# A change to a kernel

A Trainium2 kernel in raw Bass. Each change is traced through the code before it is run; then its result is given, and at the end why.

## The inputs

From the reference program:

~~~python
kernel_name = 'mk_gnn_resnorm_d1_gnn_r8_6ab0a4'
_drawn_inputs = setup_inputs
def setup_inputs(seed: int=0):
    np.random.seed(seed)
    _w = jnp.asarray
    def _rec_inputs():
        import jax
        import jax.numpy as jnp
        _gk = jax.random.key(seed)
        x = -0.0005121 + 1.001 * jax.random.normal(jax.random.fold_in(_gk, 1), (6250, 64), jnp.float32)
        src = jax.random.randint(jax.random.fold_in(_gk, 2), (200000,), 0, 6250, jnp.int32)
        dst = jax.random.randint(jax.random.fold_in(_gk, 3), (200000,), 0, 6250, jnp.int32)
        _o = jnp.argsort(dst, stable=True)
        src = src[_o]
        dst = dst[_o]
        return (x, src, dst)
    x, src, dst = _rec_inputs()
    def _L0_gnn_setup():
        import jax, jax.numpy as jnp
        import numpy as np
        N_NODES = 6250
        N_EDGES = 100000
        IN_CH = 64
        HID = 128
        OUT_CH = 64
        BN_EPS = 1e-05
        key = jax.random.key(seed)
        k = jax.random.split(key, 6)
        x = jax.random.normal(k[0], (N_NODES, IN_CH), dtype=jnp.float32)
        edge_index = jax.random.randint(k[1], (2, N_EDGES), 0, N_NODES, dtype=jnp.int64)
        gamma = jnp.ones((IN_CH,), dtype=jnp.float32)
        beta = jnp.zeros((IN_CH,), dtype=jnp.float32)
        W1 = jax.random.normal(k[2], (2 * IN_CH, HID), dtype=jnp.float32) * 0.05
        b1 = jnp.zeros((HID,), dtype=jnp.float32)
        W2 = jax.random.normal(k[3], (HID, OUT_CH), dtype=jnp.float32) * 0.05
        b2 = jnp.zeros((OUT_CH,), dtype=jnp.float32)
        return {'x': x, 'edge_index': edge_index, 'gamma': gamma, 'beta': beta, 'W1': W1, 'b1': b1, 'W2': W2, 'b2': b2}
    _L0_gnn_all = _L0_gnn_setup()
    _L0_gnn_in = {k: v for k, v in _L0_gnn_all.items() if k in ('gamma', 'beta', 'W1', 'b1', 'W2', 'b2')}
    del _L0_gnn_all
    return {'x': x, 'src': src, 'dst': dst, 'L0_gnn_gamma': _L0_gnn_in['gamma'], 'L0_gnn_beta': _L0_gnn_in['beta'], 'L0_gnn_W1': _L0_gnn_in['W1'], 'L0_gnn_b1': _L0_gnn_in['b1'], 'L0_gnn_W2': _L0_gnn_in['W2'], 'L0_gnn_b2': _L0_gnn_in['b2']}
def setup_inputs(seed=0):
    import zlib
    import numpy as np
    out = dict(_drawn_inputs(seed))
    spreads = {'L0_gnn_gamma': (1.0, 0.2),
     'L0_gnn_beta': (0.0, 0.504),
     'L0_gnn_b1': (0.0, 0.1),
     'L0_gnn_b2': (0.0, 0.1)}
    factors = {}
    for name, (base, spread) in spreads.items():
        noise = np.random.default_rng([zlib.crc32(name.encode()), seed]).standard_normal(out[name].shape)
        drawn = base * np.exp(spread * noise) if base else spread * noise
        out[name] = jnp.asarray(drawn.astype(out[name].dtype))
    for name, factor in factors.items():
        out[name] = (out[name] * factor).astype(out[name].dtype)
    return out
~~~

## The kernel

This version passes the check below. Parts that the changes do not touch are left out, as marked.

~~~python
import concourse.bass as bass
import concourse.mybir as mybir
import numpy as np
from contextlib import ExitStack
def edge_conv_program(nc, x, src, dst, gamma, beta, W1, b1, W2, b2, out):
    f32, i32, bf16 = mybir.dt.float32, mybir.dt.int32, mybir.dt.bfloat16
    ALU, ACT, AX = mybir.AluOpType, mybir.ActivationFunctionType, mybir.AxisListType
    P = 128
    N, C = x.shape
    E = src.shape[0]
    HID = W1.shape[1]
    C1 = C + 1
    TG = 4
    GE = TG * P
    WI = 2
    WE = WI * GE
    SL = 42
    NPC = 3
    SR = SL * NPC
    WB = 7
    NI = -(-E // (2 * WE)) * WI
    NW = -(-(NI // WI) // WB) * WB
    NI = NW * WI
    S = NW * WE
    BASE = (0, E - S)
    TILES = S // P
    SB = 112
    NB = TILES // SB
    PN, TN = P, -(-N // P)
    LR = N - (PN - 1) * TN
    XG = -(-TN // TG)
    TH = -(-TN // 2)
    AG = -(-TH // TG)
    AU = 2 * AG - (TN % 2 if TH % TG == 1 else 0)
    AS = 4
    NOH = 14
    AHEAD = 5
    PICKED = 28
    REST = 8
    NX = 12
    NXB = 8
    LEAD = (10.5, 5.0)
    NS = 4
    LB = NW - WB
    GROUPS = [(w, w + WB) for w in range(0, LB, WB)] + [(LB, NW - 2), (NW - 2, NW - 1), (NW - 1, NW)]
    ROWS = 64 + SL
    SCALE = -(2.0 ** 112)
    EPS = 1e-5
    FAR = 1.0e6
    GT = -(-E // P)
    ND = 6
    assert C == 64 and HID == P and S <= E < 2 * S and TILES == NB * SB and 0 < LR < TN and PN * TN <= N + SL and TN == 2 * TH - 1 and NW <= P
    assert E - S >= 1 and 2 * S - E >= GE and SB % TG == 0
    total = PICKED * TN
    picked, fill, tiles = [], [], 0
    for k in range(NI):
        if tiles == (len(picked) + 1) * TN:
            picked.append(k + 1)
        want = total * max(k - 1, 0) // (NI - REST) - tiles
        fill.append(max(0, min(want, 9, (len(picked) + 1) * TN - tiles, total - tiles)))
        tiles += fill[k]
    ahead = [min(total, max(sum(fill[0:k + 1]) + AHEAD if k else 0, min(k, 2) * NOH // 2)) for k in range(NI + 1)]
    gathered = [k for k in range(NI) if k not in picked]
    ends = {w1 * WI + 2: (n, w0 % WB, w0 % WB + w1 - w0) for n, (w0, w1) in enumerate(GROUPS)}
    LAST = NI - 3
    first_step = [0] + [k + 1 for k in picked]
    assert len(picked) == PICKED and tiles == total and picked[-1] < LAST and GROUPS[-3][1] * WI + 2 == NI - 2
    assert all(ahead[k] - NOH <= sum(fill[0:k]) for k in range(NI + 1)) and all(fill[k] == 0 for k in range(2))
    def wide_rows(k):
        return k in gathered and gathered.index(k) >= NX
    def wide_slot(i):
        return (i + NX // 2) % NXB
    taken = [k for k in range(NI) if not wide_rows(k)]
    def progress(m):
        last = 8 * (len(gathered) - NX)
        step = gathered[NX] + (NI - gathered[NX]) * m / last
        return divmod(int(4 * (step - LEAD[0] + (LEAD[0] - LEAD[1]) * m / last)), 4)
    def sides(k):
        return 1 if k == 0 else 2
    def landed(g):
        return 16 * TG * sides(gathered[g])
    def wide_landed(i):
        return 16 * TG * 2 * (i // NXB + 1)
    keys_dram = nc.dram_tensor("keys_dram", [NW, 2 * WE], bf16, kind="Internal").ap()
    reset_dram = nc.dram_tensor("reset_dram", [NW, 2 * WE], bf16, kind="Internal").ap()
    a_dram = nc.dram_tensor("a_dram", [N + SL, NPC, HID], bf16, kind="Internal").ap()
    b_dram = nc.dram_tensor("b_dram", [P * TN, HID], f32, kind="Internal").ap()
    xp_dram = nc.dram_tensor("xp_dram", [N + SL, C], f32, kind="Internal").ap()
    ctx = ExitStack()
    with ctx:
        def sb(name, shape, dt=f32):
            return ctx.enter_context(nc.sbuf_tensor(name, shape, dt))
        def pb(name, shape, dt=f32):
            return ctx.enter_context(nc.psum_tensor(name, shape, dt))
        def sem(name):
            return ctx.enter_context(nc.semaphore(name))
# ... lines 97 to 216 left out
        X_PARTS = [(0, 3 * TG), (3 * TG, TH)]
        SRC_GROUPS = [(1, 3), (3, 5), (5, NB)]
        LAST_GROUPS = [(i, h) for i in range(WI) for h in range(2)]
# ... lines 220 to 263 left out
        def overlapped(ap, start, rows_, width, stride):
            return bass.AP(tensor=ap.tensor, offset=start, ap=[[stride, rows_], [1, width]])
        def unit_tiles(u):
            return min(TG, (TN + 1 - u % 2) // 2 - u // 2 * TG)
        def node_blocks(eng, body):
            with eng.Fori(0, N // P) as b:
                body(b, b * P)
            if N % P:
                body(N // P, N - P)
        def edge_tiles(eng, body):
            with eng.Fori(0, E // P) as i:
                body(i, i * P)
            if E % P:
                body(E // P, E - P)
        @block.sync
        def _(sp):
# ... lines 280 to 301 left out
            def load_src(m):
                if m > 0:
                    sp.wait_ge(node_key_ready, m)
                for h in range(2):
                    e0 = BASE[h] + picked[m] * GE
                    sp.dma_start(src_b[:, h * GE:(h + 1) * GE],
                                 src[e0:e0 + GE].rearrange("(a e) -> a e", a=1).to_broadcast([PN, GE])).then_inc(src_b_in, 16)
# ... lines 309 to 317 left out
            def load_keys(w):
                s = w % NS
                sp.dma_start(kb[0:SR, s, :], keys_dram[w:w + 1, :].to_broadcast([SR, 2 * WE])).then_inc(key_in[s], 16)
            def load_resets(w):
                s = w % NS
                pair = bass.AP(tensor=reset_dram.tensor, offset=w * 2 * WE, ap=[[WE, 2], [0, C], [1, WE]])
                sp.dma_start(rb[:, s, :], pair).then_inc(rst_in[s], 16)
# ... lines 325 to 338 left out
            for g in range(AG):
# ... lines 340 to 342 left out
                for p0, p1 in ((0, 112), (112, PN)):
                    sp.dma_start(b_table[p0:p1, t0:t1, :], b_st[g][p0:p1, :, :, :].rearrange("p t h c -> p (t h) c")[:, 0:t1 - t0, :])\
                        .then_inc(b_first if g == 0 else b_out, 16)
            sp.wait_ge(flag_ready, 1)
            windowed = sp.value_load(in_order[0:1, 0:1], min_val=0, max_val=1)
            def starts(ap, last):
                _, firsts = nc.values_load_multi_w_load_instructions(
                    ap, engines=[mybir.EngineType.SP], min_val=0, max_val=last,
                    skip_runtime_bounds_check_because="in_order is set only where every start lies in 0..last")
                return firsts
            def load_table(w):
                s = w % NS
                firsts = starts(first_a[0:1, :, w], N)
                for h in range(2):
                    sp.dma_start(aw[:, s, h, :], a_dram[bass.ds(firsts[h], SL), :, :].rearrange("n w c -> (n w) c")).then_inc(aw_in[s], 16)
            def load_window(w):
                load_keys(w)
                load_table(w)
                load_resets(w)
            def load_nodes(b):
                if b > 0:
                    sp.wait_ge(xwin_used, b)
                for h in range(2):
                    firsts = starts(first_o[0:1, h, b * WB:(b + 1) * WB], N)
                    for p in range(WB):
                        sp.dma_start(xwin[h * 64:h * 64 + SL, p, :], xp_dram[bass.ds(firsts[p], SL), :]).then_inc(xwin_in, 16)
            def store_nodes(b):
                sp.wait_ge(y_ready, b + 1)
                for w in range(b * WB, (b + 1) * WB):
                    if w > 0:
                        sp.wait_ge(y_out, 32 * w)
                    firsts = starts(first_o[0:1, :, w], N - SL)
                    for h in range(2):
                        sp.dma_start(out[bass.ds(firsts[h], SL), :], y[h * 64:h * 64 + SL, w % WB, :]).then_inc(y_out, 16)
            with sp.If(windowed == 1):
# ... lines 378 to 391 left out
                for w in range(NW):
                    sp.wait_ge(run_ready, (w + 1) * WI)
                    if w + NS < NW:
                        load_window(w + NS)
                    if segment < PICKED and (w + 1) * WI > first_step[segment - 1] - 5:
                        load_src(segment)
                        segment += 1
                    if w >= WB and w % WB == 1:
                        load_nodes(w // WB)
                    if w >= WB and w % WB == 2:
                        store_nodes(w // WB - 1)
                sp.wait_ge(y_out, 32 * LB)
# ... lines 404 to 412 left out
                def node_block(b, first):
                    sp.wait_ge(g_step, b * 6 + 2)
                    sp.dma_start(xblk[:, :], x[bass.ds(first, P), :]).then_inc(g_x_in, 16)
                    sp.wait_ge(g_y, b + 1)
                    sp.dma_start(out[bass.ds(first, P), :], yblk[:, :]).then_inc(g_out, 16)
# ... lines 418 to 420 left out
        def _(pool):
            pool.memset(ident[:, :], 0.0).then_inc(consts_ready, 1)
            pool.wait_ge(consts_ready, 1)
            pool.affine_select(out=ident[:, :], in_=ident[:, :], compare_op=ALU.not_equal, fill=1.0, base=0,
                               pattern=[[-1, P]], channel_multiplier=1).then_inc(consts_ready, 1)
            pool.iota(slot_row[:, :], pattern=[[1, SL]], base=1, channel_multiplier=0,
# ... lines 427 to 434 left out
            def gather(g):
                k = gathered[g]
                b, q = divmod(k * TG, SB)
                for t in range(TG):
                    if (g, t) in tables_at:
                        pool.wait_ge(*tables_at[g, t])
                    for h in range(sides(k)):
                        pool.indirect_dma_start(xs[:, g, t, h, :], None, x[:, :],
                                                bass.IndirectOffsetOnAxis(ap=src_ix[:, b, q + t, h:h + 1], axis=0))\
                            .then_inc(rows_in[g], 16)
            def gather_wide(i):
# ... lines 446 to 455 left out
                for t in range(TG):
                    for h in range(2):
                        step, quarter = progress(8 * i + 2 * t + h)
                        if step >= 2 and quarter == 0:
                            pool.wait_ge(rows_sb, step - 1)
                        if step >= 2 and quarter == 1:
                            pool.wait_ge(hid_sb, step + 1)
                        if step >= 2 and quarter == 2:
                            pool.wait_ge(run_ready, step)
                        if step >= 2 and quarter == 3:
                            pool.wait_ge(oh_ready, ahead[step])
                        pool.indirect_dma_start(xb[:, u, t, h, :], None, b_dram[:, :],
# ... lines 468 to 479 left out
                def scatter(p):
                    pool.indirect_dma_start(out[:, :], bass.IndirectOffsetOnAxis(ap=tail_ix[0:ROWS, p:p + 1], axis=0),
                                            y[:, p, :], None, bounds_check=nodes, oob_is_err=False).then_inc(tail_out, 16)
# ... lines 483 to 493 left out
                def edge_tile(i, first):
                    loaded = pool.to_reg(i * 48 + 48)
                    pool.wait_ge(src_ix_ready, 2)
                    pool.wait_ge(g_in, loaded)
                    for side in range(2):
                        pool.indirect_dma_start(pair[:, side, :], None, x[:, :],
                                                bass.IndirectOffsetOnAxis(ap=pair_ix[:, side:side + 1], axis=0)).then_inc(g_pair_in, 16)
                edge_tiles(pool, edge_tile)
        @block.scalar
        def _(act):
# ... lines 504 to 529 left out
            def x_hi_piece(g):
                t0, t1 = g * TG, min(TN, g * TG + TG)
                act.activation(xtab[0:PN, t0:t1, 0, :], xn[0:PN, t0:t1, :], ACT.Copy).then_inc(x_hi, 1)
# ... lines 533 to 537 left out
            def split_hi(u):
                n = unit_tiles(u)
                act.wait_ge(a_ps, u // 2 + 1)
                if u >= 2 * AS and u % 2 == 0:
                    act.wait_ge(a_out[u // 2 % AS], 32 * (u // (2 * AS)))
                act.activation(a_st[0:PN, u // 2 % AS, 0:n, u % 2, 0, :],
                               ps_a[u % 4][0:PN, 0:n * HID].rearrange("p (t c) -> p t c", c=HID), ACT.Copy).then_inc(a_hi, 1)
            def split_mid(u):
                n = unit_tiles(u)
                act.wait_ge(a_rest, u + 1)
                act.activation(a_st[0:PN, u // 2 % AS, 0:n, u % 2, 1, :],
                               ps_a[u % 4][0:PN, 0:n * HID].rearrange("p (t c) -> p t c", c=HID), ACT.Copy).then_inc(a_mid, 1)
# ... lines 550 to 566 left out
            def last_piece(n, i, h):
                act.wait_ge(last_ps, n + 1)
                act.activation(last_v[:, :, :, i, h], last_keys_ps.rearrange("p (t w) -> p t w", w=NW), ACT.Copy).then_inc(last_ready, 1)
            def node_keys(m):
                act.wait_ge(src_b_in, 32 * m + 32)
                if m > 0:
                    act.wait_ge(node_ps, m)
                act.activation(node_key, src_b, ACT.Identity, bias=node0[0:PN, :]).then_inc(node_key_ready, 1)
            def window_onehot(k):
                w, i = divmod(k, WI)
                s = w % NS
                if i == 0:
                    act.wait_ge(key_in[s], 16 * (w // NS + 1))
                act.activation(onehot[:, k % 2, :, :],
                               kb[0:SR, s, :].rearrange("p (h e) -> p h e", h=2)[:, :, i * GE:(i + 1) * GE],
                               ACT.Abs, bias=minus_key[0:SR, :]).then_inc(distance, 1)
                act.wait_ge(distance, k + 1)
                act.activation(onehot[:, k % 2, :, :], onehot[:, k % 2, :, :], ACT.Relu, bias=ones[0:SR, 0:1],
                               scale=-1.0).then_inc(onehot_ready, 1)
# ... lines 586 to 595 left out
            with act.If(windowed == 1):
                def x_mid_piece(g):
                    t0, t1 = g * TG, min(TN, g * TG + TG)
                    act.wait_ge(x_rest, g + 1)
                    act.activation(xtab[0:PN, t0:t1, 1, :], xn[0:PN, t0:t1, :], ACT.Copy).then_inc(x_mid, 1)
                def norm_square(n, c0, c1):
                    act.wait_ge(end_step, n * ND + 4)
                    if n > 0:
                        act.wait_ge(y_out, 32 * WB * min(n, LB // WB))
                    act.activation(y[:, c0:c1, :], bias2[:, c0:c1, :], ACT.Square).then_inc(end_sq, 1)
                def norm_std(n, c0, c1):
                    act.wait_ge(end_step, n * ND + 5)
                    act.activation(norm[:, 3, c0:c1], norm[:, 2, c0:c1], ACT.Sqrt, bias=eps_col[0:ROWS, :], scale=1.0 / C).then_inc(end_std, 1)
                def take_x(k):
                    act.wait_ge(x_ps, gathered.index(k) + 1)
                    act.activation(xg[:, k % 2, :], ps_x[:, :], ACT.Copy).then_inc(x_sb, 1)
                def take_picked(k):
                    act.wait_ge(segment_ps, picked.index(k) + 1)
                    act.activation(xp, ps_g[:, :, :], ACT.Copy).then_inc(x_sb, 1)
                def take_rows(j):
                    act.wait_ge(turn_ps, j + 1)
                    act.activation(rows[:, j % 2, :, 0:C], ps_mr[:, :].rearrange("p (t c) -> p t c", c=C),
                                   ACT.Copy).then_inc(rows_sb, 1)
                def hidden(k):
                    act.wait_ge(hid_ps, k + 1)
                    act.activation(hid[:, k % 2, :, :], ps_h[:, :, :], ACT.Relu, bias=bias1[:, :]).then_inc(hid_sb, 1)
                take_x(0)
                segment = 1
                for k in range(NI - 1):
                    if k + 1 in picked:
                        take_picked(k + 1)
                    if 1 <= k <= 2:
                        last_piece(2 * k - 1, *LAST_GROUPS[2 * k - 1])
                    if k >= 2:
                        take_rows(k - 2)
                    if k >= LAST:
                        window_onehot(k + 1)
                    if k + 1 in gathered and not wide_rows(k + 1):
                        take_x(k + 1)
                    hidden(k)
                    if k <= 1:
                        last_piece(2 * k, *LAST_GROUPS[2 * k])
                    if k == 0:
                        window_onehot(1)
                    if k + 2 <= LAST:
                        window_onehot(k + 2)
                    for g in range(2 * k, min(2 * k + 2, XG)):
                        x_mid_piece(g)
                    if segment < PICKED and k == first_step[segment - 1] + 1:
                        node_keys(segment)
                        segment += 1
                    if k in ends and k < NI - 2:
                        norm_square(*ends[k])
                    if k - 1 in ends:
# ... lines 650 to 661 left out
                def edge_tile(i, first):
                    act.wait_ge(g_merged, i * P + 1)
                    act.dma_start(pair_ix[:, 0:1], src[bass.ds(first, P)].rearrange("(p a) -> p a", a=1)).then_inc(g_in, 16)
                    act.dma_start(pair_ix[:, 1:2], dst[bass.ds(first, P)].rearrange("(p a) -> p a", a=1)).then_inc(g_in, 16)
                    act.dma_start(dst_row[:, :], dst[bass.ds(first, P)].rearrange("(a e) -> a e", a=1)).then_inc(g_in, 16)
                    act.wait_ge(g_x_ps, i + 1)
                    act.activation(xf, ps_x[0:C, 0:2 * P], ACT.Copy).then_inc(g_x_sb, 1)
                    act.wait_ge(g_hid_ps, i + 1)
                    act.activation(hid[:, 0, 0, 0:P], ps_h[:, 0, 0:P], ACT.Relu, bias=bias1[:, :]).then_inc(g_hid_sb, 1)
                edge_tiles(act, edge_tile)
                def node_block(b, first):
                    act.wait_ge(g_acc_ps, b + 1)
                    act.wait_ge(g_step, b * 6 + 1)
                    act.activation(acc[:, :], ps_acc[:, 0:C1], ACT.Copy).then_inc(g_acc_sb, 1)
                    act.wait_ge(g_step, b * 6 + 11)
                    act.activation(cen_sq[:, :], cen[:, :], ACT.Square, accum_out=nrm[:, 2:3]).then_inc(g_sq, 1)
                    act.wait_ge(g_sq, b + 1)
                    act.activation(nrm[:, 3:4], nrm[:, 2:3], ACT.Sqrt, bias=eps_col[:, :], scale=1.0 / C).then_inc(g_std, 1)
                node_blocks(act, node_block)
        @block.vector
        def _(dve):
            done = [0]
            def chain(ins):
                done[0] += 1
                ins.then_inc(dve_step, 1)
                dve.wait_ge(dve_step, done[0])
# ... lines 688 to 745 left out
            def split_rest(u):
                n = unit_tiles(u)
                bank = ps_a[u % 4][0:PN, 0:n * HID].rearrange("p (t c) -> p t c", c=HID)
                dve.wait_ge(a_hi, u + 1)
                dve.tensor_tensor(bank, bank, a_st[0:PN, u // 2 % AS, 0:n, u % 2, 0, :], ALU.subtract).then_inc(a_rest, 1)
            def split_lo(u):
                n = unit_tiles(u)
                bank = ps_a[u % 4][0:PN, 0:n * HID].rearrange("p (t c) -> p t c", c=HID)
                dve.wait_ge(a_mid, u + 1)
                dve.tensor_tensor(a_st[0:PN, u // 2 % AS, 0:n, u % 2, 2, :], bank, a_st[0:PN, u // 2 % AS, 0:n, u % 2, 1, :],
                                  ALU.subtract).then_inc(a_lo, 1)
            def take_src(n):
                b0, b1 = SRC_GROUPS[n]
                dve.wait_ge(src_ps, n + 2)
                dve.tensor_copy(src_ix[:, b0:b1, :, :],
                                ps_src[(n + 1) % 2][:, 0:(b1 - b0) * 2 * SB].rearrange("p (b h q) -> p b q h", h=2, q=SB))\
                    .then_inc(src_ix_ready, 1)
            dve.wait_ge(step_ready, 1)
            dve.tensor_scalar(reset[:, :, :], step[:, :, 0:WE], SCALE, None, ALU.mult).then_inc(reset_ready, 1)
            split_rest(0)
            for u in range(AU):
                if u + 1 < AU:
                    split_rest(u + 1)
                if u == 0:
                    dve.wait_ge(src_in, 32)
                    dve.tensor_copy(src_f[:, :, 1:NB, :], src_tv[0:SB, :, 1:NB, :]).then_inc(src_f_ready, 1)
                split_lo(u)
                if u in (3, 5, 7):
                    take_src((u - 3) // 2)
            for g in range(AU - AG):
                dve.wait_ge(b_ps, g + 1)
                if g >= 2:
                    dve.wait_ge(a_out[(AG + g - 2) % AS], 32 * len(range((AG + g - 2) % AS, AG, AS)))
                dve.tensor_copy(b_st[g][0:PN, 0:TG, 1, :], ps_a[(2 * (AG + g) + 1) % 4][0:PN, :].rearrange("p (t c) -> p t c", c=HID))\
                    .then_inc(b_odd, 1)
            dve.wait_ge(bias_ps, 1)
            dve.tensor_tensor(bias1[:, :], ps_bias, b1c[:, :], ALU.add).then_inc(weights_ready, 1)
            dve.wait_ge(win_in, 32)
            chain(dve.memset(first_a[:, 0, 0:1], 0))
            chain(dve.tensor_copy(first_f[:, :, :], first_a[:, :, :]))
            dve.sem_inc(firsts_ready, 1)
            chain(dve.tensor_copy(first_o[:, :, :], first_a[:, :, :]))
            chain(dve.tensor_copy(first_o[:, 1, 0:1], first_a[:, 0, NW:NW + 1]))
            chain(dve.tensor_tensor(span[:, :, :], first_f[:, :, 1:NW + 1], first_f[:, :, 0:NW], ALU.subtract))
            chain(dve.tensor_reduce(order[:, 0:1], span[:, :, :].rearrange("a h w -> a (h w)"), AX.X, ALU.max))
            chain(dve.tensor_scalar(order[:, 1:2], order[:, 0:1], -1.0, float(SL - 1), ALU.mult, ALU.add))
            chain(dve.tensor_scalar(order[:, 0:1], dst_r[0:1, 1, GE:GE + 1], -1.0, -1.0, ALU.mult, ALU.add))
            chain(dve.tensor_tensor(order[:, 2:3], order[:, 0:1], first_f[:, 0, NW:NW + 1], ALU.add))
            chain(dve.tensor_scalar(order[:, 0:1], first_f[:, 0, LB - 1:LB], -1.0, -float(SL), ALU.mult, ALU.add))
            chain(dve.tensor_tensor(order[:, 3:4], order[:, 0:1], first_f[:, 0, NW:NW + 1], ALU.add))
            chain(dve.tensor_scalar(order[:, 4:5], first_f[:, 1, LB - 1:LB], -1.0, float(N - SL), ALU.mult, ALU.add))
            dve.wait_ge(order_ps, 1)
            chain(dve.tensor_scalar(order[:, 5:6], ps_order, -1.0, None, ALU.mult))
            chain(dve.tensor_reduce(order[:, 6:7], order[:, 1:6], AX.X, ALU.min))
            dve.tensor_scalar(in_order[:, :], order[:, 6:7], 0.0, None, ALU.is_ge).then_inc(flag_ready, 1)
            chain(dve.memset(ps_acc[:, 0:GE - SL], 0.0))
            chain(dve.tensor_copy(slots_ps, slot_row[:, :]))
            dve.wait_ge(tail_ps, 1)
            chain(dve.tensor_scalar(tail_f[0:ROWS, :], ps_tail[:, 0:WB], slot0[0:ROWS, :], None, ALU.add))
            chain(dve.tensor_tensor(tail_far[0:ROWS, :], tail_f[0:ROWS, :], ps_tail[:, 1:WB + 1], ALU.is_ge))
            dve.scalar_tensor_tensor(tail_ix[0:ROWS, :], tail_far[0:ROWS, :], FAR, tail_f[0:ROWS, :], ALU.mult, ALU.add).then_inc(tail_ready, 1)
            chain(dve.tensor_copy(win_pick[:, :], win_key[:, :]))
            chain(dve.tensor_scalar(win_pick[0:1, 1:2], first_f[:, 0, NW:NW + 1], -1.0, None, ALU.add))
            dve.wait_ge(b_ps, AG)
            for h in range(2):
                chain(dve.tensor_scalar(last_r[:, h, :], dst_r[:, h, 1:WE + 1], win_pick[:, h:h + 1], None, ALU.subtract))
                dve.scalar_tensor_tensor(last_r[:, h, :], step[:, h, 1:WE + 1], 0.0, last_r[:, h, :], ALU.is_gt, ALU.mult).then_inc(last_r_ready, 1)
            dve.wait_ge(keys_out, 48)
            for s in range(AS):
                dve.wait_ge(a_out[s], 32 * len(range(s, AG, AS)))
            dve.wait_ge(flag_ready, 1)
            windowed = dve.value_load(in_order[0:1, 0:1], min_val=0, max_val=1)
            with dve.If(windowed == 1):
                def take_nodes(m):
                    dve.wait_ge(node_key_ready, m + 1)
                    if m > 0:
                        dve.wait_ge(oh_ready, m * TN)
                    dve.tensor_copy(ps_k[0:PN, :], node_key.bitcast(f32)).then_inc(node_ps, 1)
                    dve.wait_ge(node_ps, m + 1)
                def x_rest_piece(g):
                    t0, t1 = g * TG, min(TN, g * TG + TG)
                    dve.wait_ge(x_hi, g + 1)
                    dve.tensor_tensor(xn[0:PN, t0:t1, :], xn[0:PN, t0:t1, :], xtab[0:PN, t0:t1, 0, :], ALU.subtract).then_inc(x_rest, 1)
                def x_lo_piece(g):
                    t0, t1 = g * TG, min(TN, g * TG + TG)
                    dve.wait_ge(x_mid, g + 1)
                    dve.tensor_tensor(xtab[0:PN, t0:t1, 2, :], xn[0:PN, t0:t1, :], xtab[0:PN, t0:t1, 1, :], ALU.subtract).then_inc(x_lo, 1)
                def node_onehot(n):
                    if n % TN == 0:
                        take_nodes(n // TN)
                    dve.tensor_scalar(oh[0:PN, n % NOH, :], node_keys_ps, n % TN + 0.5, None, ALU.is_equal).then_inc(oh_ready, 1)
                def add_bias(n, c0, c1):
                    wn = c1 - c0
                    dve.tensor_tensor(bias2[:, c0:c1, :], acc_v[:, c0:c1, C:C1].to_broadcast([ROWS, wn, C]),
                                      b2b[0:ROWS, :].rearrange("p (a c) -> p a c", a=1).to_broadcast([ROWS, wn, C]),
                                      ALU.mult).then_inc(added, 1)
                    dve.wait_ge(added, n * 2 + 1)
                    dve.tensor_tensor(sums[:, c0:c1, :], acc_v[:, c0:c1, 0:C], bias2[:, c0:c1, :], ALU.add).then_inc(added, 1)
                def norm_sum(n, c0, c1):
                    wn = c1 - c0
                    dve.wait_ge(added, n * 2 + 2)
                    dve.wait_ge(xwin_in, 32 * WB * min(n + 1, NW // WB))
                    dve.scalar_tensor_tensor(sums[:, c0:c1, :], sums[:, c0:c1, :], 0.0, xwin[:, c0:c1, :], ALU.max, ALU.add)\
                        .then_inc(end_step, 1)
                    dve.wait_ge(end_step, n * ND + 1)
                    dve.sem_inc(xwin_used, 1)
                    dve.tensor_reduce(norm[:, 0, c0:c1], sums[:, c0:c1, :], AX.X, ALU.add).then_inc(end_step, 1)
                    dve.wait_ge(end_step, n * ND + 2)
                    dve.tensor_scalar(norm[:, 1, c0:c1], norm[:, 0, c0:c1], 1.0 / C, None, ALU.mult).then_inc(end_step, 1)
                    dve.wait_ge(end_step, n * ND + 3)
                    dve.tensor_tensor(bias2[:, c0:c1, :], sums[:, c0:c1, :],
                                      norm[:, 1, c0:c1].rearrange("p (w a) -> p w a", a=1).to_broadcast([ROWS, wn, C]),
                                      ALU.subtract).then_inc(end_step, 1)
                def norm_var(n, c0, c1):
                    dve.wait_ge(end_sq, n + 1)
                    dve.tensor_reduce(norm[:, 2, c0:c1], y[:, c0:c1, :], AX.X, ALU.add).then_inc(end_step, 1)
                def norm_scale(n, c0, c1):
                    wn = c1 - c0
                    dve.wait_ge(end_std, n + 1)
                    dve.reciprocal(norm[:, 4, c0:c1], norm[:, 3, c0:c1]).then_inc(end_step, 1)
                    dve.wait_ge(end_step, n * ND + 6)
                    dve.tensor_tensor(y[:, c0:c1, :], bias2[:, c0:c1, :],
                                      norm[:, 4, c0:c1].rearrange("p (w a) -> p w a", a=1).to_broadcast([ROWS, wn, C]),
                                      ALU.mult).then_inc(y_ready, 1)
                n = 0
                for k in range(NI + 3):
                    upto = ahead[min(k, NI)]
                    early = max(n, upto - 4)
                    if k == NI + 2:
                        dve.wait_ge(acc_ps, 1)
                    elif k >= 2:
                        dve.wait_ge(turn_ps, k - 1)
                    if k in ends:
                        add_bias(*ends[k])
                    if 2 <= k <= NI + 1:
                        if k == 2:
                            dve.wait_ge(last_ready, len(LAST_GROUPS))
                            chain(dve.memset(rows[:, :, :, C:C1], 1.0))
                        dve.tensor_tensor(pick[:, k % 2, :, :], slots_v,
                                          last_key[:, k - 2, :, :].rearrange("p t h -> p (t h)")
                                          .rearrange("p (n a) -> p n a", a=1).to_broadcast([P, TG * 2, SL]),
                                          ALU.is_equal).then_inc(pick_ready, 1)
                    if k - 1 in ends and k < NI - 1:
                        norm_var(*ends[k - 1])
                    if k - 2 in ends and k < NI - 1:
                        norm_scale(*ends[k - 2])
                    if k == NI:
                        norm_sum(*ends[NI])
                    if k == 1:
                        dve.wait_ge(b_out, 32 * (AG - 1))
                    for n in range(n, early):
                        node_onehot(n)
                    n = early
                    if 1 <= k <= NI:
                        w, i = divmod(k - 1, WI)
                        s = w % NS
                        dve.wait_ge(msg_ps, k)
                        if i == 0:
                            dve.wait_ge(rst_in[s], 16 * (w // NS + 1))
                        dve.tensor_tensor_scan(runmax[:, (k - 1) % 2, :], rb[:, s, i * GE:(i + 1) * GE], ps_mr[:, :],
                                               runmax[:, k % 2, GE - 1:GE], ALU.add, ALU.max).then_inc(run_ready, 1)
                    for g in range(2 * k, min(2 * k + 2, XG)):
                        x_rest_piece(g)
                    for g in range(max(0, 2 * k - 2), min(2 * k, XG)):
                        x_lo_piece(g)
                    if k in ends and k != NI:
                        norm_sum(*ends[k])
                    for n in range(n, upto):
                        node_onehot(n)
                    n = upto
                    if k == NI - 1:
                        norm_var(*ends[k - 1])
                        norm_scale(*ends[k - 1])
                    if k == NI:
                        norm_var(*ends[k])
                        norm_scale(*ends[k])
                norm_var(*ends[NI + 2])
                norm_scale(*ends[NI + 2])
            with dve.Else():
                dve.wait_ge(node_key_ready, 1)
                dve.wait_ge(last_r_ready, 2)
                dve.memset(best[0:C, :], SCALE).then_inc(g_msg, 1)
                dve.memset(best[C:C1, :], 0.0).then_inc(g_msg, 1)
                dve.memset(msg[C:C1, :], 1.0).then_inc(g_msg, 1)
                def edge_tile(i, first):
                    dve.wait_ge(g_in, i * 48 + 48)
                    dve.tensor_scalar(col_row[:, :], dst_row[:, :], 1.0, None, ALU.add).then_inc(g_col, 1)
                    dve.wait_ge(g_msg_ps, i + 1)
                    dve.wait_ge(g_col, i + 1)
                    dve.tensor_copy(msg[0:C, :], ps_mr[0:C, 0:P]).then_inc(g_msg, 1)
                    with dve.Fori(0, P) as e:
                        node = dve.value_load(col_row[0:1, bass.ds(e, 1)], min_val=0, max_val=N)
                        dve.wait_ge(g_msg, i + 4)
                        dve.wait_ge(g_merged, i * P + e + 1)
                        dve.tensor_tensor(best[0:C1, bass.ds(node, 1)], best[0:C1, bass.ds(node, 1)], msg[:, bass.ds(e, 1)],
                                          ALU.max).then_inc(g_merged, 1)
                edge_tiles(dve, edge_tile)
                def node_block(b, first):
                    dve.wait_ge(g_merged, GT * P + 1)
                    dve.tensor_copy(msg[:, :], best[0:C1, bass.ds(first + 1, P)]).then_inc(g_block, 1)
                    n0 = b * 6 + 6
                    dve.wait_ge(g_acc_sb, b + 2)
                    dve.scalar_tensor_tensor(res[:, :], b2b[:, :], acc[:, C:C1], acc[:, 0:C], ALU.mult, ALU.add).then_inc(g_step, 1)
                    dve.wait_ge(g_x_in, b * 16 + 16)
                    dve.wait_ge(g_step, n0 + 1)
                    dve.scalar_tensor_tensor(res[:, :], res[:, :], 0.0, xblk[:, :], ALU.max, ALU.add).then_inc(g_step, 1)
                    dve.wait_ge(g_step, n0 + 2)
                    dve.tensor_reduce(nrm[:, 0:1], res[:, :], AX.X, ALU.add).then_inc(g_step, 1)
                    dve.wait_ge(g_step, n0 + 3)
                    dve.tensor_scalar(nrm[:, 1:2], nrm[:, 0:1], 1.0 / C, None, ALU.mult).then_inc(g_step, 1)
                    dve.wait_ge(g_step, n0 + 4)
                    dve.tensor_scalar(cen[:, :], res[:, :], nrm[:, 1:2], None, ALU.subtract).then_inc(g_step, 1)
                    dve.wait_ge(g_std, b + 1)
                    dve.reciprocal(nrm[:, 4:5], nrm[:, 3:4]).then_inc(g_step, 1)
                    dve.wait_ge(g_out, b * 16 + 16)
                    dve.wait_ge(g_step, n0 + 6)
                    dve.tensor_scalar(yblk[:, :], cen[:, :], nrm[:, 4:5], None, ALU.mult).then_inc(g_y, 1)
                node_blocks(dve, node_block)
        @block.tensor
        def _(pe):
            pe.wait_ge(consts_ready, 2)
            pe.wait_ge(src_f_ready, 1)
            for h in range(2):
                last = pe.transpose(ps_src[0][:, h * SB:(h + 1) * SB], src_f[:, h, 0, :], ident[0:SB, 0:SB])
            last.then_inc(src_ps, 1)
            for g in range(AG):
                q0, q1 = g * TG, min(TH, g * TG + TG)
                for n in range(2):
                    if q0 == X_PARTS[n][0]:
                        pe.wait_ge(x_in[n], 48)
                if g >= 2:
                    pe.wait_ge(xt_sb, g - 1)
                for q in range(q0, q1):
                    last = pe.transpose(ps_xt[g % 2][:, (q - q0) * PN:(q - q0 + 1) * PN], xn_v[0:PN, q, :], ident[0:PN, 0:PN])
                last.then_inc(xt_ps, 1)
            pe.wait_ge(fold_sum_ready, 2)
            pe.wait_ge(part_ready, 1)
            pe.matmul(ps_sum, fold, stat[:, AG:AG + 1], start=True, stop=True).then_inc(sum_ps, 1)
            pe.wait_ge(consts_ready, 4)
            pe.matmul(ps_slot, slot_rep[:, :], ones[0:1, 0:1], start=True, stop=True).then_inc(slot_ps, 1)
            pe.wait_ge(sq_ready, 1)
            pe.matmul(ps_var, fold, stat[:, AG + 2:AG + 3], start=True, stop=True).then_inc(var_ps, 1)
            def transpose_src(n):
                b0, b1 = SRC_GROUPS[n]
                for b in range(b0, b1):
                    for h in range(2):
                        c0 = ((b - b0) * 2 + h) * SB
                        last = pe.transpose(ps_src[(n + 1) % 2][:, c0:c0 + SB], src_f[:, h, b, :], ident[0:SB, 0:SB])
                last.then_inc(src_ps, 1)
            def table_tiles(g):
                q0, q1 = g * TG, min(TH, g * TG + TG)
                if g >= 2:
                    pe.wait_ge(a_lo, 2 * g - 2)
                for q in range(q0, q1):
                    for h in range(min(2, TN - 2 * q)):
                        last = pe.matmul(ps_a[(2 * g + h) % 4][0:PN, (q - q0) * HID:(q - q0 + 1) * HID],
                                         xt[h * C:(h + 1) * C, q * PN:(q + 1) * PN], w_ab[h * C:(h + 1) * C, :], start=True, stop=True)
                last.then_inc(a_ps, 1)
            pe.wait_ge(slot_key_ready, 1)
            pe.wait_ge(fold_ready, 1)
            table_tiles(0)
            pe.wait_ge(fold_ready, 2)
            pe.matmul(ps_bias, w_a[0:C, :], bn[0:C, 5:6], start=True, stop=True).then_inc(bias_ps, 1)
            for g in range(AG):
                if g + 1 < AG:
                    table_tiles(g + 1)
                if g == 0:
                    pe.wait_ge(src_f_ready, 2)
                    transpose_src(0)
                if g == 1:
                    pe.wait_ge(src_ix_ready, 2)
                    transpose_src(1)
                if g == 4:
                    pe.wait_ge(src_ix_ready, 3)
                    transpose_src(2)
            for g in range(AG):
                q0, q1 = g * TG, min(TH, g * TG + TG)
                if g == 0:
                    pe.wait_ge(weights_ready, 1)
                if g < 2:
                    pe.wait_ge(a_lo, min(2 * (AG + g - 1), AU))
                else:
                    pe.wait_ge(b_even, g - 1)
                    pe.wait_ge(b_odd, g - 1)
                for q in range(q0, q1):
                    for h in range(min(2, TN - 2 * q)):
                        last = pe.matmul(ps_a[(2 * (AG + g) + h) % 4][0:PN, (q - q0) * HID:(q - q0 + 1) * HID],
                                         xt[h * C:(h + 1) * C, q * PN:(q + 1) * PN], w_xs[h * C:(h + 1) * C, :], start=True, stop=True)
                last.then_inc(b_ps, 1)
            pe.wait_ge(order_ready, 1)
            pe.matmul(ps_order, order_col[:, :], ones[0:NW, 0:1], start=True, stop=True).then_inc(order_ps, 1)
            pe.wait_ge(firsts_ready, 1)
            pe.wait_ge(b_even, AG)
            pe.wait_ge(b_odd, AU - AG)
            pe.matmul(ps_tail[0:64, :], ones[0:1, 0:64], first_f[:, 0, LB:NW + 1], start=True, stop=True)
            pe.matmul(ps_tail[64:ROWS, :], ones[0:1, 0:SL], first_f[:, 1, LB:NW + 1], start=True, stop=True).then_inc(tail_ps, 1)
            pe.wait_ge(weights_ready, 2)
            pe.wait_ge(tail_ready, 1)
            pe.wait_ge(ones_ready, 3)
            pe.wait_ge(flag_ready, 1)
            windowed = pe.value_load(in_order[0:1, 0:1], min_val=0, max_val=1)
            with pe.If(windowed == 1):
                def wide(n):
                    t = n % TN
                    for h in range(2):
                        last = pe.matmul(ps_g[:, h, :], xtab[0:PN, t, 0:2, :].rearrange("p w c -> p (w c)"),
                                         oh[0:PN, n % NOH, h * GE:(h + 1) * GE], start=t == 0, stop=t == TN - 1)
                    if t == TN - 1:
                        last.then_inc(segment_ps, 1)
                def narrow(n):
                    for h in range(2):
                        pe.matmul(ps_g[h * C:(h + 1) * C, h, :], xtab[0:PN, n % TN, 2, :],
                                  oh[0:PN, n % NOH, h * GE:(h + 1) * GE], start=False, stop=False)
                def select(n, upto):
                    if n < upto and n % TN == 0:
                        parts = (wide, narrow)
                    else:
                        parts = (narrow, wide)
                    for m in range(n, upto):
                        if m < TN and (m % TG == 0 or m == n):
                            pe.wait_ge(x_lo, m // TG + 1)
                        pe.wait_ge(oh_ready, m + 1)
                        parts[0](m)
                    for m in range(n, upto):
                        parts[1](m)
                def last_piece(m, i, h):
                    pe.wait_ge(last_r_ready, h + 1)
                    if m >= 1:
                        pe.wait_ge(last_ready, m)
                    for t in range(TG):
                        e0 = (i * TG + t) * P
                        last = pe.transpose(last_keys_ps[:, t * NW:(t + 1) * NW], last_r[:, h, e0:e0 + P], ident[0:NW, 0:NW])
                    last.then_inc(last_ps, 1)
                def rows_across(k):
                    g = gathered.index(k)
                    pe.wait_ge(rows_in[g], landed(g))
                    for t in range(TG):
                        last = pe.transpose(ps_x[:, t * P:(t + 1) * P], xs[:, g, t, :, :].rearrange("p h c -> p (h c)"), ident[:, :])
                    last.then_inc(x_ps, 1)
                pe.wait_ge(zeros_ready, 4)
                rows_across(0)
                def messages(j):
                    for h in range(2):
                        last = pe.matmul(ps_mr[h * C:(h + 1) * C, :], w2[:, :], hid[:, j % 2, h, :], start=True, stop=True)
                    last.then_inc(msg_ps, 1)
                def turn(j):
                    pe.wait_ge(run_ready, j + 1)
                    for t in range(TG):
                        last = pe.transpose(ps_mr[:, t * P:(t + 1) * P], runmax[:, j % 2, t * P:(t + 1) * P], ident[:, :])
                    last.then_inc(turn_ps, 1)
                def rows_wide(k):
                    i = gathered.index(k) - NX
                    u = wide_slot(i)
                    pe.wait_ge(wide_in[u], wide_landed(i))
                    for h in range(2):
                        for t in range(TG):
                            last = pe.matmul(ps_h[:, h, t * P:(t + 1) * P], xb[:, u, t, h, :], ident[:, :], is_transpose=True,
                                             start=t == 0, stop=False)
                    last.then_inc(wide_ps, 1)
                def hidden_dst(k):
                    w, i = divmod(k, WI)
                    s = w % NS
                    if i == 0:
                        pe.wait_ge(aw_in[s], 32 * (w // NS + 1))
                    for h in range(2):
                        last = pe.matmul(ps_h[:, h, :], aw[:, s, h, :], onehot[:, k % 2, h, :], start=not wide_rows(k), stop=wide_rows(k))
                    if wide_rows(k):
                        last.then_inc(hid_ps, 1)
                def hidden_src(k):
                    for h in range(2):
                        if k in picked:
                            last = pe.matmul(ps_h[:, h, :], w_xs[:, :], xp[:, h, :], start=False, stop=True)
                        else:
                            last = pe.matmul(ps_h[:, h, :], w_xs[h * C:(h + 1) * C, :], xg[h * C:(h + 1) * C, k % 2, :],
                                             start=False, stop=True)
                    last.then_inc(hid_ps, 1)
                def sums_of(j):
                    w, i = divmod(j, WI)
                    p = w % WB
                    pe.wait_ge(pick_ready, j + 1)
                    for t in range(TG):
                        for h in range(2):
                            last = pe.matmul(ps_acc[h * 64:h * 64 + SL, p * C1:(p + 1) * C1], pick[:, j % 2, t * 2 + h, :],
                                             rows[:, j % 2, t * 2 + h, :], start=(i == 0 and t == 0),
                                             stop=(i == WI - 1 and t == TG - 1))
                    if j == NI - 1:
                        last.then_inc(acc_ps, 1)
                def hidden_layer(k):
                    if wide_rows(k):
                        rows_wide(k)
                        hidden_dst(k)
                    else:
                        hidden_dst(k)
                        hidden_src(k)
                def older(k):
                    if k >= 2:
                        pe.wait_ge(rows_sb, k - 1)
                    messages(k - 1)
                    if k >= 2:
                        sums_of(k - 2)
                n = 0
                for k in range(NI - 1):
                    if 1 <= k <= 2:
                        last_piece(2 * k - 1, *LAST_GROUPS[2 * k - 1])
                    if k >= 2:
                        turn(k - 2)
                    if k == 0:
                        pe.wait_ge(x_sb, 1)
                        pe.wait_ge(onehot_ready, 1)
                    else:
                        pe.wait_ge(hid_sb, k)
                    if k + 1 in gathered and not wide_rows(k + 1):
                        rows_across(k + 1)
                    if k == 1:
                        pe.wait_ge(onehot_ready, 2)
                    if k >= LAST:
                        older(k)
                    hidden_layer(k)
                    if k <= 1:
                        last_piece(2 * k, *LAST_GROUPS[2 * k])
                    if 1 <= k < LAST:
                        older(k)
                    if k + 1 in picked:
                        pe.wait_ge(x_sb, taken.index(k + 1) + 1)
                    select(n, n + fill[k])
                    n += fill[k]
                turn(NI - 3)
                pe.wait_ge(hid_sb, NI - 1)
                pe.wait_ge(rows_sb, NI - 2)
                messages(NI - 2)
                sums_of(NI - 3)
                hidden_layer(NI - 1)
                turn(NI - 2)
                pe.wait_ge(rows_sb, NI - 1)
                sums_of(NI - 2)
                pe.wait_ge(hid_sb, NI)
                messages(NI - 1)
                turn(NI - 1)
                pe.wait_ge(rows_sb, NI)
                sums_of(NI - 1)
            with pe.Else():
                def edge_tile(i, first):
                    gathered = pe.to_reg(i * 32 + 32)
                    pe.wait_ge(consts_ready, 4)
                    pe.wait_ge(g_pair_in, gathered)
                    for side in range(2):
                        last = pe.transpose(ps_x[0:C, side * P:(side + 1) * P], pair[:, side, :], ident[:, :])
                    last.then_inc(g_x_ps, 1)
                    pe.wait_ge(g_x_sb, i + 1)
                    pe.matmul(ps_h[:, 0, 0:P], w_xs[0:C, :], xf[:, 0:P], start=True, stop=False)
                    pe.matmul(ps_h[:, 0, 0:P], w_ab[0:C, :], xf[:, P:2 * P], start=False, stop=True).then_inc(g_hid_ps, 1)
                    pe.wait_ge(g_hid_sb, i + 1)
                    pe.matmul(ps_mr[0:C, 0:P], w2[:, :], hid[:, 0, 0, 0:P], start=True, stop=True).then_inc(g_msg_ps, 1)
                edge_tiles(pe, edge_tile)
                def node_block(b, first):
                    pe.wait_ge(g_acc_sb, b + 1)
                    pe.wait_ge(g_block, b + 1)
                    pe.transpose(ps_acc[:, 0:C1], msg[:, :], ident[0:C1, 0:C1]).then_inc(g_acc_ps, 1)
                node_blocks(pe, node_block)
_INS = ["x", "src", "dst", "L0_gnn_gamma", "L0_gnn_beta", "L0_gnn_W1", "L0_gnn_b1", "L0_gnn_W2", "L0_gnn_b2"]
def kernel(**inputs):
    import concourse.bacc as bacc
    from concourse.bass_utils import run_bass_kernel_spmd as run
    nc = bacc.Bacc("TRN2", target_bir_lowering=False, num_devices=1)
    arrays, args = {}, []
    for name in _INS:
        a = np.ascontiguousarray(inputs[name])
        arrays[f"in_{name}"] = a
        args.append(nc.dram_tensor(f"in_{name}", a.shape, mybir.dt.from_np(a.dtype), kind="ExternalInput").ap())
    out = nc.dram_tensor("out_0", inputs["x"].shape, mybir.dt.float32, kind="ExternalOutput").ap()
    edge_conv_program(nc, *args, out)
    r = run(nc, [arrays], core_ids=[0])
    return r.results[0]["out_0"]
~~~

## The check

Each version is built for the chip and then run in the instruction-level simulator with its race detector on. The run must end, and the outputs must be finite and agree with the reference within bounds. A version can fail by a data race, a semaphore race, a deadlock, NaN or inf, wrong values, a read of memory that it has not written, or a refusal by the build. The simulator fills memory that was never written with NaN and refuses most reads of bytes that still belong to an earlier tile.

## Change 1, to the kernel above

~~~diff
--- before.py
+++ after.py
@@ -1056,18 +1056,18 @@
                     for h in range(2):
                         pe.matmul(ps_g[h * C:(h + 1) * C, h, :], xtab[0:PN, n % TN, 2, :],
                                   oh[0:PN, n % NOH, h * GE:(h + 1) * GE], start=False, stop=False)
-                def select(n, upto):
-                    if n < upto and n % TN == 0:
-                        parts = (wide, narrow)
-                    else:
-                        parts = (narrow, wide)
+                def select(n, upto, between):
                     for m in range(n, upto):
                         if m < TN and (m % TG == 0 or m == n):
                             pe.wait_ge(x_lo, m // TG + 1)
                         pe.wait_ge(oh_ready, m + 1)
-                        parts[0](m)
+                        if m % TN < TN - 1:
+                            wide(m)
+                    between()
                     for m in range(n, upto):
-                        parts[1](m)
+                        narrow(m)
+                    if n < upto and upto % TN == 0:
+                        wide(upto - 1)
                 def last_piece(m, i, h):
                     pe.wait_ge(last_r_ready, h + 1)
                     if m >= 1:
@@ -1163,11 +1163,13 @@
                     hidden_layer(k)
                     if k <= 1:
                         last_piece(2 * k, *LAST_GROUPS[2 * k])
-                    if 1 <= k < LAST:
+                    if 1 <= k < LAST and k + 1 in picked:
                         older(k)
-                    if k + 1 in picked:
                         pe.wait_ge(x_sb, taken.index(k + 1) + 1)
-                    select(n, n + fill[k])
+                    def older_between():
+                        if 1 <= k < LAST and k + 1 not in picked:
+                            older(k)
+                    select(n, n + fill[k], older_between)
                     n += fill[k]
                 turn(NI - 3)
                 pe.wait_ge(hid_sb, NI - 1)
~~~

### Trace

1. Hunk by hunk.
 - `select` gains a parameter `between`. It now waits on `x_lo` and `oh_ready` and issues `wide(m)` for every tile but a segment's last. It then calls `between()`, issues all `narrow(m)`, and issues the closing `wide(upto - 1)` if the segment ends. Touched: `ps_g`, `xtab`, `oh`, `segment_ps`.
 - The main PE loop keeps `older(k)` before `select` only when `k + 1 in picked`. For other k below `LAST`, `older(k)` becomes `older_between`, called inside `select`. Touched: `ps_mr`, `ps_acc`, `msg_ps`, and the waits on `rows_sb` and `pick_ready`.

2. Constants. N = 6250 gives TN = 49, TH = 25, AG = 7, XG = 13. E = 200000 with WE = 1024 gives NI = 98*2 = 196 and NW = 98. total = 28*49 = 1372, NI - REST = 188, LAST = 193.
 `fill`, first trips: `fill[0]` = `fill[1]` = 0. k = 2 gives 1372//188 = 7, k = 3 gives 7, k = 4 gives 7, k = 5 gives 8, k = 6 gives 7, k = 7 gives 7. k = 8 wants 8 and is cut to 49 - 43 = 6. At k = 9 `tiles` is 49, so 10 enters `picked`, and `fill[9]` = min(58 - 49, 9) = 9.

3. Does the new order of `wide` and `narrow` keep the accumulation group of `ps_g` sound? `wide` has `start=t == 0`, `stop=t == TN - 1`; `narrow` has `start=False`. `fill` is capped by `(len(picked) + 1) * TN - tiles`, so one `select` never crosses a segment.
 - First tile (n = 49 at k = 9): `wide(49)` clears and overwrites both banks, then the other wides add, then the narrows add.
 - Middle (k = 5, tiles 21 to 28): all add.
 - Last (k = 8, tiles 43 to 48): `wide` for 43 to 47, then narrow for 43 to 48. `upto` = 49 is a multiple of TN, so `wide(48)` closes and increments `segment_ps`.
 Each tile gets one wide and one narrow. The Trainium skill's PSUM page says the first matmul with the clear flag must come first in its bank and quadrants, and it does. The sums differ only in fp32 rounding order. Closed.

4. Can `wide(49)` overwrite `ps_g` while ScalarE copies it out? At k = 9, `k + 1 in picked` holds, so `older(9)` and `pe.wait_ge(x_sb, taken.index(k + 1) + 1)` still precede `select`. The wait stands under the merged `if`, whose extra condition `1 <= k < LAST` holds for every pick, since `picked[0]` = 10 and `picked[-1] < LAST` is asserted. Closed by that wait.

5. Are `oh` slots freed as before? VectorE at step k waits `turn_ps` at k - 1, which is `turn(k - 2)`, issued by PE at its step k after all of `select` of step k - 1. Matmuls start and complete in program order. The assertion `ahead[k] - NOH <= sum(fill[0:k])` bounds the write-ahead. Closed.

6. Do the accumulation on `ps_g` and the groups in `older` disturb one another? `messages` writes `ps_mr` and `sums_of` writes `ps_acc`, in separate names from `ps_g`. The allocation lines are left out, but the passing code already has open `ps_g` groups across `older` calls from one step to the next, with `wide` of t = 0 issued at an earlier step, so the interleaving is not a new kind. Inside `older`, `rows_sb` at k - 1 guards the overwrite of `ps_mr`, and that wait travels with it.

7. Is there a cycle now that PE waits for `oh_ready` before `messages(k - 1)`? PE at step k, with k + 1 not picked, needs `oh_ready` >= sum(fill[0:k+1]) before `between()`. Only then does `messages(k - 1)` raise `msg_ps` to k.
 VectorE at step k sets `upto = ahead[k]` and `early = max(n, upto - 4)`, and makes the one-hots up to `early`. It then executes `dve.wait_ge(msg_ps, k)`, and only after the scan makes the rest up to `upto`.
 So PE can proceed only if `early` >= sum(fill[0:k+1]).

8. First trips and a middle one.
 - k = 2: `ahead` = max(7 + 5, 14) = 14, early 10, needed 7.
 - k = 5: sum 29, `ahead` 34, early 30, needed 29.
 - k = 8: sum 49, early 50, needed 49. `node_onehot(49)` calls `take_nodes(1)`, which needs `node_key_ready` 2. ScalarE gives that at its step 1 through `k == first_step[segment - 1] + 1`.
 Uncapped, from k = 1 on, `ahead` is at least sum + AHEAD = sum + 5, so early is at least sum + 1 and suffices by at least one tile.
 For k = 2, 3 and 4, does `x_lo` cycle as well? PE at k = 2 covers m = 0 to 6 and needs `x_lo` 2. VectorE's `x_lo_piece` at step 1 does g = 0 and 1, after `msg_ps` 1 from `older(1)`, which `select` with fill 0 does not hold back. At k = 3, tiles 7 to 13 need `x_lo` up to 4, and step 2 gives g = 2 and 3. At k = 4, tiles 14 to 20 need up to 6, and step 3 gives 4 and 5. At k = 5, tiles 21 to 28 need up to 28//4 + 1 = 8, and step 4 gives 6 and 7. At k = 6, tile 35 needs 9, and step 5 gives 10. Closed.

9. Last trips, where `ahead` is capped by `min(total, ...)`. Segment 27 ends at 1323 tiles: k = 183 wants 1372*182//188 = 1328 and is cut to 1323.
 - k = 184: 185 is picked; want 1335 - 1323 = 12, capped at 9, tiles 1332.
 - k = 185: want 1342 - 1332 = 10, capped at 9, tiles 1341.
 - k = 186: 1350, fill 9.
 - k = 187: 1357, fill 7.
 - k = 188: 1364, fill 7.
 - k = 189: 1372, fill 8.
 - k = 190: 191 is picked.
 So `ahead[188]` = 1369 and `ahead[189]` = min(1372, 1377) = 1372.
 VectorE enters step 189 with n = 1369. `early` = max(1369, 1372 - 4) = 1369. It makes no early one-hot, then waits for `msg_ps` >= 189.
 PE at step 189: 190 is not in `picked` and 189 < 193, so `older(189)` is deferred. `select(1364, 1372, ...)` runs its waits to m = 1371. For m = 1369 it waits for `oh_ready` >= 1370, while the count stands at 1369.
 `msg_ps` stands at 188, from `messages(187)`. Its next increment is `messages(188)` inside `between()`, behind that wait. Each engine waits for the other, and no other engine increments `oh_ready` or `msg_ps` in the printed code.
 In the code before the change, `older(189)` preceded `select`, so the same counts were harmless.

10. Is this branch taken? It lies under `pe.If(windowed == 1)`. Edges are sorted by `dst` and average 32 per node, so a 1024-edge window spans about 32 nodes, below SL = 42. The flag is expected to be 1.

11. Weighing. The reorder of the `ps_g` group, the slot reuse and the pick hand-over all close. The cycle between PE and VectorE at step 189 follows from the counts alone on every schedule, and no data race was found ahead of it. The forecast is that the run stalls near the end, with PE on `oh_ready` 1370 and VectorE on `msg_ps` 189.

Verdict before the run: it deadlocks (chance of passing: 3 in 100).

### Result

The version deadlocked.

~~~text
DeadlockException: Deadlock detected!
simulate(): machine quiescent with 25 timeline(s) still parked — deadlock:
  core 0 I-10344: parked on SemWait { wait: SyncWait { sync_type: semaphore, id: 214, ant_name: Some("run_ready"), wait_mode: sem_ge_imm, wait_value: Some(189), wait_reg: None }, receive_overhead_ns: 8 }
  core 0 I-12271: parked on SemWait { wait: SyncWait { sync_type: semaphore, id: 204, ant_name: Some("segment_ps"), wait_mode: sem_ge_imm, wait_value: Some(28), wait_reg: None }, receive_overhead_ns: 8 }
  core 0 I-15237: parked on SemWait { wait: SyncWait { sync_type: semaphore, id: 212, ant_name: Some("msg_ps"), wait_mode: sem_ge_imm, wait_value: Some(189), wait_reg: None }, receive_overhead_ns: 11 }
[cut]
~~~

## Trying a fix

Step 9 found this cycle: `msg_ps` 189 is VectorE's wait, and `segment_ps` 28 is ScalarE's for pick 191. PE's `oh_ready` 1370 is likely in the cut part. VectorE's early batch must cover `sum(fill[0:k + 1])`, which leaves PE's new order untouched.

~~~diff
--- before.py
+++ after.py
@@ -871,5 +871,5 @@
                 for k in range(NI + 3):
                     upto = ahead[min(k, NI)]
-                    early = max(n, upto - 4)
+                    early = max(n, upto - 4, sum(fill[0:k + 1]))
                     if k == NI + 2:
                         dve.wait_ge(acc_ps, 1)
~~~

At step 189 `early` becomes 1372, so tiles 1369 to 1371 precede the `msg_ps` wait. Elsewhere `upto - 4` or `n` already covers the sum, so nothing moves. The three slots held tiles 1355 to 1357, which PE finished before `turn(187)`, for which VectorE has waited. No segment starts there, and later fills are zero. What remains is a race or a cycle in the last steps that the stall hid, which looks unlikely. Chance of passing: 94 in 100.

The patched version passed the check.

The run confirms that the wider early batch removes the stall and that no second fault was hidden behind it; the patched version was not run on a chip. The patch cures the fault: PE's new order stays whole. It gives up only VectorE's freedom at step 189 to scan before making three one-hots. Another place to mend is PE, where `older(189)` could precede `select`, at the cost of the change's order there.

## Why change 1 failed

The rule comes from the code: a blocked in-order queue cannot issue the increment behind its wait. A producer's work done before its own wait must therefore cover everything that the other engine needs before it can raise that wait's semaphore.

In the passing kernel `older(k)` preceded `select`, so `messages(k - 1)` was issued before PE waited for any one-hot of step k, and the cap in `ahead` did no harm. A chip would hang too (not run).

The trace in hindsight. The forecast was right, and step 9 decided it. The recount against the code gives `fill` 7, 7, 7, 8, 7, 7, 6, 9 from k = 2; sums 1323, 1332, 1341, 1350, 1357, 1364, 1372 for k = 183 to 189; and `x_lo` needs 2, 4, 6, 8, 9 for k = 2 to 6. Steps 2, 8 and 9 hold. Step 10 guessed the flag from average degree; waits on `msg_ps` and `segment_ps` exist only in the windowed branch, so the result settles it. Step 6 rested on left-out allocation lines and on the passing code's open groups; the patched version passing supports it in the simulator. The trace named no second fault, and the run of the patched version showed none.

To carry over. When work that raises one engine's semaphore is moved behind waits on a look-ahead producer, compare the amount produced before that producer's own wait with the amount now needed, at every step, the ones where a cap such as `min(total, ...)` cuts the lead included.
